# A change to a kernel

A Trainium2 kernel in raw Bass. Each change is traced through the code before it is run; then its result is given, and at the end why.

## The kernel

This version passes the check below. Parts that the changes do not touch are left out, as marked.

~~~python
from contextlib import ExitStack
import numpy as np
import concourse.bass as bass
from concourse import mybir
F32 = mybir.dt.float32
F32R = mybir.dt.float32r
I32 = mybir.dt.int32
ACT = mybir.ActivationFunctionType
ALU = mybir.AluOpType
AX_X = mybir.AxisListType.X
B, S, D = 16, 128, 128
E, F = 8, 512
NE = E + 1
FC = F // 128
SLOTS = NE * FC
TB = 4
NT = B // TB
N = TB * S
H, DH = 16, 8
SCALE = float(np.float32(1.0) / np.sqrt(DH).astype(np.float32))
LANGS, RANK = 4, 16
NEG = -1.0e30
GI, GJ = 4, 4
# ... lines 24 to 27 left out
HALVES = 2
# ... lines 29 to 33 left out
for _f in range(NT):
    if _f < 2:
        FIRST_AUX.append((("bias", "setup")[_f], 0, 0))
    if _f:
# ... lines 38 to 43 stand in the diff
LATER_SLOT = {3: 0, 5: 1, 9: 2, 11: 3, 13: 4}
ACT_SLOT = {7: 1, 10: 2}
SPLIT_SLOT = 8
def build(nc, a, out):
    with ExitStack() as ctx:
        def sb(name, shape, dt=F32):
            return ctx.enter_context(nc.sbuf_tensor(name, shape, dt))
        def sem(name):
            return ctx.enter_context(nc.semaphore(name))
        def dram(name, shape):
            return nc.dram_tensor(name, shape, F32, kind="Internal").ap()
        q_rows = dram("q_rows", (ROW_MASK, GI, B * S))
        k_rows = dram("k_rows", (ROW_MASK + 1, GI, B * S))
        mask_row = dram("mask_row", (B, S))
# ... lines 58 to 65 stand in the diff
        one_minus = sb("one_minus", [128, B])
        gates = sb("gates", [128, NE, B])
# ... lines 68 to 76 stand in the diff
        lora_b_nat = sb("lora_b_nat", [128, LANGS, RANK])
        lora_a_t = sb("lora_a_t", [128, 64])
        lora_b_t = sb("lora_b_t", [64, D])
        embed = sb("embed", [LANGS, D])
        lang_i = sb("lang_i", [64, B], I32)
        lang_f = sb("lang_f", [64, B])
        lang_of = sb("lang_of", [64, 2])
        lang_sel = sb("lang_sel", [64, B])
        lang_one = sb("lang_one", [LANGS, B])
        len_i = sb("len_i", [B, 1], I32)
        len_f = sb("len_f", [B, 1])
# ... lines 88 to 93 stand in the diff
        x1_lo = sb("x1_lo", [128, NT, N], F32R)
        act_p = [sb(f"act_p{n}", [128, N]) for n in range(3)]
        act_hi = [sb(f"act_hi{n}", [128, N], F32R) for n in range(3)]
        act_lo = [sb(f"act_lo{n}", [128, N], F32R) for n in range(3)]
        xg = sb("xg", [128, TB, S])
        xg_hi = [sb(f"xg_hi{n}", [128, N], F32R) for n in range(3)]
        xg_lo = [sb(f"xg_lo{n}", [128, N], F32R) for n in range(3)]
        x_in = sb("x_in", [128, TB, D])
        side_in = sb("side_in", [128, TB, D])
        lap_zy = sb("lap_zy", [128, TB, S])
        dif_a = sb("dif_a", [128, TB, D])
# ... lines 105 to 112 left out
        b_diag = stage[:, 0:2 * D].rearrange("p (k d) -> p k d", k=2)
        b_cols = stage[:, 2 * D:4 * D].rearrange("p (k d) -> p k d", k=2)
        b_sum = stage[:, 4 * D:5 * D]
        x3_t = side_in
        x3_stage = lap_zy
        low_sel = dif_a[0:64]
        one_sel = dif_b[0:LANGS]
        v_stage = stage[:, 0:TB * H * VW].rearrange("p (b h w) -> p b h w", b=TB, h=H)
        phase1 = ExitStack()
        def sb1(name, shape, dt=F32):
            return phase1.enter_context(nc.sbuf_tensor(name, shape, dt))
# ... lines 124 to 127 left out
        def sb2(name, shape, dt=F32):
            return phase2.enter_context(nc.sbuf_tensor(name, shape, dt))
# ... lines 130 to 134 left out
        for tiles, constant in ((k_blocks, 0.0), (q_plain, 1.0), (q_blocks, 0.0), (k_plain, 1.0)):
            for tile in tiles:
                end += int(np.prod(tile.shape[1:]))
# ... lines 138 to 140 left out
        neg_max = [sb2(f"neg_max{n}", [128, 2, H]) for n in range(2)]
        max_rows = [sb2(f"max_rows{n}", [2 * H, S]) for n in range(2)]
        self_arg = [sb2(f"self_arg{n}", [128, H]) for n in range(2)]
        self_exp = [sb2(f"self_exp{n}", [128, H]) for n in range(4)]
        probs_t = [sb2(f"probs_t{n}", [128, GJ, S]) for n in range(4)]
        v_prev = [sb2(f"v_prev{n}", [128, PAIR, H, VW]) for n in range(2)]
        v_self = [sb2(f"v_self{n}", [128, PAIR, H, DH]) for n in range(2)]
        x3_nat = [sb2(f"x3_nat{n}", [128, PAIR, D]) for n in range(2)]
        v_blocks = [sb2(f"v_blocks{n}", [128, GI * V_STEP]) for n in range(2)]
        pv_own = [sb2(f"pv_own{n}", [128, HALVES, S]) for n in range(2)]
        v_self_w = [sb2(f"v_self_w{n}", [128, H, DH]) for n in range(2)]
        denom = [sb2(f"denom{n}", [128, H]) for n in range(2)]
        rdenom = [sb2(f"rdenom{n}", [128, H]) for n in range(2)]
        numer = [sb2(f"numer{n}", [128, H, DH]) for n in range(2)]
        attn = [sb2(f"attn{n}", [128, H, DH]) for n in range(2)]
# ... lines 156 to 163 left out
        aux_ps = phase1p.enter_context(bank("aux_ps"))
        phase1p.close()
        s_ps = [ctx.enter_context(bank(f"s_ps{n}")) for n in range(2)]
        st_ps = [ctx.enter_context(bank(f"st_ps{n}")) for n in range(2)]
# ... lines 168 to 174 stand in the diff
        w_loaded = [sem(f"w_loaded{n}") for n in range(3)]
        w_hi_done, w_lo_done = sem("w_hi_done"), sem("w_lo_done")
        gate_loaded, gates_ready = sem("gate_loaded"), sem("gates_ready")
        self_summed = sem("self_summed")
# ... lines 179 to 182 left out
        dve_step = sem("dve_step")
        lap_ready = sem("lap_ready")
        dif_ready = sem("dif_ready")
        aux_written, aux_rounded, aux_drained = sem("aux_written"), sem("aux_rounded"), sem("aux_drained")
# ... lines 187 to 190 left out
        xg_made, xg_rounded, xg_ready = sem("xg_made"), sem("xg_rounded"), sem("xg_ready")
# ... lines 192 to 215 left out
        attn_done = sem("attn_done")
        attn_turned, attn_copied = sem("attn_turned"), sem("attn_copied")
        out_written, out_ready = sem("out_written"), sem("out_ready")
        out_stored = [sem(f"out_stored{n}") for n in range(2)]
# ... lines 220 to 227 stand in the diff
            e, k = divmod(w, 3)
            src = (a["L1_cond_" + "W" + "gud"[k]][e] if e < E else a["L1_cond_" + "S" + "gud"[k]])
            return src.rearrange("(c p) d -> p c d", p=128) if k == 2 else src
        def part_raw(w):
            t = w_raw[w % 3][:]
            return t.rearrange("p (c d) -> p c d", c=FC) if w % 3 == 2 else t
# ... lines 234 to 251 left out
        def wait(eng, semaphore, value):
            if not isinstance(value, int) or value > 0:
                eng.wait_ge(semaphore, value)
        block = ctx.enter_context(nc.Block())
        @block.sync
        def _(sp):
            def load_part(w):
                if w >= 3:
                    sp.wait_ge(w_lo_done, w - 2)
                sp.dma_start(part_raw(w), part_src(w)).then_inc(w_loaded[w % 3], 16)
# ... lines 262 to 265 left out
            def load_side(f):
                if f:
                    sp.wait_ge(aux_written, aux_of("side", f - 1) + 1)
                sp.dma_start(side_in[:], blockwise(a["fside_BxSxS_0"][TB * f:TB * f + TB])).then_inc(side_loaded, 16)
            def store_rows(dst, tok, places):
                of_place = dst[0:ROW_MASK].rearrange("(j s r) i n -> j s (r i) n", j=GJ, s=3)
# ... lines 272 to 275 left out
            def later_stores(t, n):
                sp.wait_ge(aux_drained, n + 3)
                store_rows(k_rows, bass.ds(t * N, N), K_SLOTS)
                sp.wait_ge(aux_drained, n + 4)
                sp.dma_start(blockwise(v_prev_d[bass.ds(t * TB, TB)]),
                             v_stage.rearrange("p b h w -> p b (h w)")).then_inc(later_stored, 16)
# ... lines 282 to 293 stand in the diff
                    kind, f, b = step
                    n = aux_of(*step)
                    if kind == "diffuse" and f + 1 < NT:
                        load_x(f + 1)
                    if kind == "query":
                        sp.wait_ge(aux_drained, n + 1)
# ... lines 300 to 302 left out
                    if kind == "natural":
                        sp.wait_ge(aux_drained, n + 1)
# ... lines 305 to 309 left out
            sp.dma_start(k_rows[ROW_MASK:], mask_row.rearrange("b s -> (b s)").unsqueeze(0).unsqueeze(0)
                         .to_broadcast([1, GI, B * S])).then_inc(later_stored, 16)
            with sp.Fori(1, NT) as t:
                later_stores(t - 1, (t - 1) * len(LATER_AUX) + N_FIRST)
            def load_blocks(dst, src, tok, semaphore):
                for j in range(GJ):
                    r = slice(3 * DH * j, 3 * DH * (j + 1))
                    sp.dma_start(dst[r, :, j].bitcast(F32), src[r, :, tok]).then_inc(semaphore, 16)
            def load_first(p, m):
                tok = bass.ds(p * PAIR * S, PAIR * S)
                load_blocks(k_blocks[m % 2], k_rows, tok, first_loaded[m % 2])
                sp.dma_start(k_blocks[m % 2][ROW_MASK:ROW_MASK + 1].rearrange("p i j n -> p (i j) n").bitcast(F32),
                             mask_row.rearrange("b s -> (b s)").unsqueeze(0).unsqueeze(0)[:, :, tok]
                             .to_broadcast([1, H, PAIR * S])).then_inc(first_loaded[m % 2], 16)
# ... lines 324 to 356 left out
            for m in range(2):
                sp.dma_start(q_blocks[m][ROW_MASK:ROW_MASK + 1].rearrange("p i j n -> p (i j) n").bitcast(F32),
                             k_plain[m][127:128, 0:1].bitcast(F32).to_broadcast([1, H, PAIR * S])).then_inc(ones_placed, 16)
# ... lines 360 to 378 left out
        def _(pe):
            mm, turn = nc.tensor.matmul, nc.tensor.transpose
            def three(dst, w_h, w_l, x_h, x_l, start=True, stop=True):
                mm(dst, w_h, x_h, start=start, stop=False)
                mm(dst, w_h, x_l, start=False, stop=False)
                return mm(dst, w_l, x_h, start=False, stop=stop)
            def diffuse(f):
                pe.wait_ge(dif_ready, f + 1)
# ... lines 387 to 393 stand in the diff
                n = aux_of(kind, f, b)
                pe.wait_ge(aux_drained, n)
                if kind == "diffuse":
                    diffuse(f)
                elif kind == "bias":
                    pe.wait_ge(cols_spread, 1)
# ... lines 400 to 412 stand in the diff
                        pe.wait_ge(proj_ready, 2)
                    three(aux_ps[:], w_qkv_h[:, 0], w_qkv_l[:, 0], in_hi[:], in_lo[:]).then_inc(aux_written, 1)
                else:
                    tok = slice(b * S, (b + 1) * S)
                    three(aux_ps[:, 0:3 * D], in_hi[:, tok], in_lo[:, tok], w_qkv_h[:].rearrange("p k d -> p (k d)"),
                          w_qkv_l[:].rearrange("p k d -> p (k d)")).then_inc(aux_written, 1)
            def later_step(m, t):
                pe.wait_ge(aux_drained, t * len(LATER_AUX) + N_FIRST + m)
                kind = LATER_AUX[m]
                if kind == "lora_a":
                    pe.wait_ge(acc_drained, t + 1)
                    last = mm(aux_ps[0:64, :], lora_a_t[:], x1[:, t].rearrange("p b s -> p (b s)"), start=True, stop=True)
                elif kind == "lora_b":
                    mm(aux_ps[:], lora_b_t[:], low_sel.rearrange("p b s -> p (b s)"), start=True, stop=False)
                    last = mm(aux_ps[:], embed[:], one_sel.rearrange("p b s -> p (b s)"), start=False, stop=True)
                elif kind == "key":
                    pe.wait_ge(in_lo_ready, t + 1)
                    last = three(aux_ps[:], w_qkv_h[:, 1], w_qkv_l[:, 1], in_hi[:], in_lo[:])
                elif kind == "value":
                    for b in range(TB):
                        tok = slice(b * S, (b + 1) * S)
# ... lines 434 to 440 stand in the diff
                chunk = slice(c * 128, (c + 1) * 128)
                if isinstance(t, int) and c == 0:
                    pe.wait_ge(w_lo_done, 3 * e + 1)
                wait(pe, silu_done, t * SLOTS + k - 2)
                three(g_ps[k % 3][:], w_hi[:, e, 0, chunk], w_lo[:, e, 0, chunk], x1_hi[:, t], x1_lo[:, t])\
                    .then_inc(g_written, 1)
            def up_product(t, k):
                e, c = divmod(k, FC)
                chunk = slice(c * 128, (c + 1) * 128)
                if c == 0:
                    if isinstance(t, int):
                        pe.wait_ge(w_lo_done, 3 * e + 2)
                    pe.wait_ge(xg_ready, t * NE + e + 1)
                wait(pe, prod_done, t * SLOTS + k - 2)
                three(u_ps[k % 3][:], w_hi[:, e, 1, chunk], w_lo[:, e, 1, chunk], xg_hi[e % 3][:], xg_lo[e % 3][:])\
                    .then_inc(u_written, 1)
            def down_product(t, k):
                e, c = divmod(k, FC)
# ... lines 459 to 461 left out
                if k == 0:
                    wait(pe, acc_drained, t)
                pe.wait_ge(act_lo_done, t * SLOTS + k + 1)
# ... lines 465 to 475 stand in the diff
                for step in first_at(k):
                    first_step(*step)
                if k >= 2:
                    down_product(0, k - 2)
            with pe.Fori(1, NT) as t:
                for k in range(SLOTS):
                    gate_product(t, k)
# ... lines 483 to 489 left out
            def half(n):
                return slice(n % 2 * S, (n % 2 + 1) * S)
            def scores(b, n, i):
                if i == 0:
                    pe.wait_ge(first_loaded[n // 2 % 2], loaded(b, n, 6))
                wait(pe, max_done, b * GI + i - 1)
                mm(s_ps[i % 2][:], q_plain[n // 2 % 2][0:ROW_MASK + 1, i, half(n)],
                   k_blocks[n // 2 % 2][0:ROW_MASK + 1, i, :, half(n)], start=True, stop=True).then_inc(s_written, 1)
# ... lines 498 to 504 stand in the diff
                    pe.wait_ge(second_loaded[n // 2 % 2], loaded(b, n, 5))
                    pe.wait_ge(max_placed[n % 2], placed(b, n))
                wait(pe, exp_done, b * GI + i - 1)
                mm(st_ps[i % 2][:], k_plain[n // 2 % 2][0:ROW_MAX + 2, i, half(n)],
                   q_blocks[n // 2 % 2][0:ROW_MAX + 2, i, :, half(n)], start=True, stop=True).then_inc(st_written, 1)
            def weigh(b, n, i):
# ... lines 511 to 516 left out
                mm(pv_ps[i // 2][:], v_blocks[n % 2][:, window:window + 128], probs_t[i][:].rearrange("p j s -> p (j s)"),
                   start=(i % 2 == 0), stop=(i % 2 == 1)).then_inc(pv_written, 1)
            def turn_pv(b, n):
                for taken in pv_taken:
# ... lines 521 to 531 stand in the diff
            def body(b, n, first=False, s_next=True, turn_next=True):
                if turn_next:
                    turn_max(b + 1, n + 1)
                for i in range(GI):
# ... lines 536 to 560 left out
            pe.wait_ge(aux_drained, LAST_STEP)
# ... lines 562 to 566 left out
            pe.wait_ge(aux_drained, LAST_STEP + 1)
            pe.wait_ge(ones_placed, 32)
            body(0, 0, first=True)
            pe.wait_ge(aux_drained, LAST_STEP + 3)
            body(1, 1)
            pe.wait_ge(aux_drained, LAST_STEP + 4)
# ... lines 573 to 577 left out
            weigh(B - 1, B - 1, GI - 1)
            turn_pv(B - 1, B - 1)
            turn_attn(B - 1, B - 1)
            project(B - 1, B - 1)
# ... lines 582 to 595 stand in the diff
            def first_step(kind, f, b):
                n = aux_of(kind, f, b)
                if kind in ("natural", "setup", "bias"):
                    return
                act.wait_ge(aux_written, n + 1)
                if kind == "diffuse":
                    activation(x1_hi[:, f], aux_ps[:], ACT.Identity)
                    activation(x1[:, f].rearrange("p b s -> p (b s)"), aux_ps[:], ACT.Identity).then_inc(aux_rounded, 1)
                elif kind == "side":
                    activation(in_hi[:], aux_ps[:], ACT.Identity).then_inc(aux_rounded, 1)
                else:
                    wait(act, rows_stored, 48 * f)
                    activation(rows_hi[:], aux_ps[:], ACT.Identity, bias=cols[:, 0:1]).then_inc(aux_rounded, 1)
            def later_step(m, t):
                n = t * len(LATER_AUX) + N_FIRST + m
                if LATER_AUX[m] == "lora_b":
                    act.wait_ge(aux_drained, n + 1)
                    activation(in_hi[:], x3_t[:].rearrange("p b s -> p (b s)"), ACT.Identity).then_inc(in_rounded, 1)
                elif LATER_AUX[m] == "key":
                    act.wait_ge(aux_written, n + 1)
                    act.wait_ge(rows_stored, t * 48 + 48 * NT)
                    activation(rows_hi[:], aux_ps[:], ACT.Identity, bias=cols[:, 1:2]).then_inc(aux_rounded, 1)
            def silu(t, k):
                wait(act, act_lo_done, t * SLOTS + k - 2)
                act.wait_ge(g_written, t * SLOTS + k + 1)
                activation(act_p[k % 3][:], g_ps[k % 3][:], ACT.Silu).then_inc(silu_done, 1)
# ... lines 622 to 625 left out
            def round_xg(t, e):
                wait(act, u_written, t * SLOTS + (e - 3) * FC + FC)
                act.wait_ge(xg_made, t * NE + e + 1)
                activation(xg_hi[e % 3][:], xg[:].rearrange("p b s -> p (b s)"), ACT.Identity).then_inc(xg_rounded, 1)
            split_part(0)
            split_part(1)
# ... lines 632 to 651 stand in the diff
                activation(w_qkv_h[:, 1:3], w_raw4[:, 1:3], ACT.Identity).then_inc(proj_hi, 1)
            for k in range(SLOTS):
                e, c = divmod(k, FC)
                for step in first_at(k - 1):
# ... lines 656 to 659 left out
                if e + 1 < NE and c < 3:
                    split_part(3 * (e + 1) + c)
# ... lines 662 to 665 left out
            with act.Fori(1, NT) as t:
                for k in range(SLOTS):
                    e, c = divmod(k, FC)
# ... lines 669 to 677 left out
            def copy_max(b, n):
# ... lines 679 to 681 left out
                activation(max_rows[n % 2][:], max_ps[0:2 * H, 0:S], ACT.Identity).then_inc(max_copied, 1)
# ... lines 683 to 689 left out
            def take_first(b, n):
                act.wait_ge(pv_written, b * GI + 2)
                wait(act, pv_turned, b - 1)
                for j in range(GJ):
                    rows = slice(32 * j, 32 * j + 32)
                    last = activation(pv_own[n % 2][rows, 0], pv_ps[0][rows, j * S:(j + 1) * S], ACT.Identity)
                last.then_inc(pv_taken[0], 1)
            def copy_attn(b, n):
                act.wait_ge(attn_turned, b + 1)
                activation(attn_t[n % 2][:], out_ps[:, 2 * D:3 * D], ACT.Identity).then_inc(attn_copied, 1)
# ... lines 700 to 723 left out
        def _(dve):
            tt, stt, ts = nc.vector.tensor_tensor, nc.vector.scalar_tensor_tensor, nc.vector.tensor_scalar
            steps = [0]
            def chain(ins):
                steps[0] += 1
                ins.then_inc(dve_step, 1)
                dve.wait_ge(dve_step, steps[0])
            def over_s(z):
                return z.unsqueeze(2).to_broadcast([z.shape[0], TB, S])
            def diffuse_ops(f):
                x = x_in
                z = z_all[:, :, TB * f:TB * f + TB]
                def ready():
                    dve.wait_ge(x_loaded, 16 * (f + 1))
# ... lines 738 to 749 stand in the diff
                ]
            def first_step(kind, f, b):
                n = aux_of(kind, f, b)
                if kind == "natural":
                    m = TB * f + b
                    dve.wait_ge(aux_written, n + 1)
# ... lines 756 to 762 stand in the diff
                    tt(b_sum, aux_ps[:, 0:D], bias_nat[:, 0], ALU.add).then_inc(bias_done, 1)
                    tt(bias_kp[:], aux_ps[:, 2 * D:3 * D], bias_nat[:, 1], ALU.add).then_inc(bias_done, 1)
                    dve.wait_ge(bias_done, 2)
# ... lines 766 to 773 stand in the diff
                if kind == "setup":
                    dve.wait_ge(aux_written, n + 1)
                    nc.vector.tensor_copy(lora_a_t[:], aux_ps[:, 0:64])
                    nc.vector.tensor_copy(lora_b_t[:], aux_ps[0:64, 128:256]).then_inc(aux_drained, 1)
                    return
                dve.wait_ge(aux_rounded, rounded_of(kind, f))
                if kind == "diffuse":
                    tt(x1_lo[:, f], aux_ps[:], x1_hi[:, f].bitcast(F32), ALU.subtract).then_inc(aux_drained, 1)
                elif kind == "side":
                    tt(in_lo[:], aux_ps[:], in_hi[:].bitcast(F32), ALU.subtract).then_inc(aux_drained, 1)
                else:
                    stt(rows_lo[:], aux_ps[:], cols[:, 0:1], rows_hi[:].bitcast(F32), ALU.add, ALU.subtract)\
                        .then_inc(aux_drained, 1)
            def sum_self(f, b):
                m = TB * f + b
                dve.wait_ge(prod_made, m + 1)
                nc.vector.tensor_reduce(self_score[:, m].rearrange("p (i j) -> p i j", i=GI),
                                        qk_prod[b % 2][:].rearrange("p (j r i) -> p i j r", i=GI, j=GJ),
                                        AX_X, ALU.add).then_inc(self_summed, 1)
            def later_step(m, t):
                n = t * len(LATER_AUX) + N_FIRST + m
                kind = LATER_AUX[m]
                flat = x3_t[:].rearrange("p b s -> p (b s)")
                if kind != "key":
                    dve.wait_ge(aux_written, n + 1)
                if kind == "lora_a":
                    nc.vector.tensor_copy(one_sel, over_s(lang_one[:, bass.ds(t * TB, TB)]))
                    tt(low_sel, aux_ps[0:64].rearrange("p (b s) -> p b s", b=TB),
                       over_s(lang_sel[:, bass.ds(t * TB, TB)]), ALU.mult).then_inc(aux_drained, 1)
                elif kind == "lora_b":
                    tt(flat, x1[:, t].rearrange("p b s -> p (b s)"), aux_ps[:], ALU.add).then_inc(aux_drained, 1)
                elif kind == "key":
                    dve.wait_ge(aux_rounded, t + N_ROUNDED + 1)
                    stt(rows_lo[:], aux_ps[:], cols[:, 1:2], rows_hi[:].bitcast(F32), ALU.add, ALU.subtract)\
                        .then_inc(aux_drained, 1)
                elif kind == "value":
                    dve.wait_ge(ones_set, 1)
                    dve.wait_ge(later_stored, t * 32 + 16)
                    tt(v_stage[:, :, :, 0:DH], aux_ps[:].rearrange("p (b h r) -> p b h r", b=TB, r=DH),
                       bias_nat[:, 2].rearrange("p (h r) -> p h r", r=DH).unsqueeze(1).to_broadcast([128, TB, H, DH]),
# ... lines 814 to 820 stand in the diff
            def product(t, k):
                dve.wait_ge(u_written, t * SLOTS + k + 1)
                dve.wait_ge(silu_done, t * SLOTS + k + 1)
                tt(act_p[k % 3][:], act_p[k % 3][:], u_ps[k % 3][:], ALU.mult).then_inc(prod_done, 1)
            def split_act(t, k):
                dve.wait_ge(act_hi_done, t * SLOTS + k + 1)
                tt(act_lo[k % 3][:], act_p[k % 3][:], act_hi[k % 3][:].bitcast(F32), ALU.subtract).then_inc(act_lo_done, 1)
            def add_experts(t):
# ... lines 829 to 835 stand in the diff
            chain(ts(one_minus[:], shared_b[:], -1.0, 1.0, ALU.mult, ALU.add))
            tt(gates[:, 0:E], probs_b[:].rearrange("p (b e) -> p e b", e=E),
# ... lines 838 to 843 stand in the diff
                chain(nc.vector.tensor_copy(lang_f[:], lang_i[:]))
                ts(lang_sel[:], lang_f[:], lang_of[:, 0:1], None, ALU.is_equal)
                ts(lang_one[:], lang_f[0:LANGS], lang_of[0:LANGS, 1:2], None, ALU.is_equal)
                ts(mask_sb[:], key_pos[:], len_f[:, 0:1], NEG, ALU.is_ge, ALU.mult).then_inc(mask_ready, 1)
                dve.wait_ge(proj_hi, 2)
                nc.vector.tensor_copy(b_cols, cols[:, 2:4].unsqueeze(2).to_broadcast([128, 2, D])).then_inc(cols_spread, 1)
                stt(w_qkv_l[:, 0], w_raw4[:, 0], SCALE, w_qkv_h[:, 0].bitcast(F32), ALU.mult, ALU.subtract).then_inc(proj_ready, 1)
                tt(w_qkv_l[:, 1:3], w_raw4[:, 1:3], w_qkv_h[:, 1:3].bitcast(F32), ALU.subtract).then_inc(proj_ready, 1)
            pre = {}
            for f in range(1, NT):
                for n, op in enumerate(diffuse_ops(f)):
# ... lines 855 to 886 left out
            def split_max(b, n):
                own = self_score[:, b].rearrange("p (i j) -> p i j", i=GI)
                part = neg_max[n % 2][:].rearrange("p c (i j) -> p c i j", i=GI)
                dve.wait_ge(max_done, b * GI + GI)
                tt(max_all[n % 2][:], max_key[n % 2][:], own, ALU.max).then_inc(small_step, 1)
                wait(dve, max_turned, b - 1)
                dve.wait_ge(small_step, b * 2 + 1)
                ts(part[:, 0].bitcast(F32R), max_all[n % 2][:], -1.0, None, ALU.mult).then_inc(small_step, 1)
                wait(dve, self_exp_done, b - 1)
                tt(self_arg[n % 2][:].rearrange("p (I j c) -> p I c j", I=HALVES, j=GJ),
                   self_score[:, b].rearrange("p (I c j) -> p I c j", I=HALVES, j=GJ),
                   max_all[n % 2][:].rearrange("p (I c) j -> p I c j", I=HALVES), ALU.subtract).then_inc(self_arg_ready, 1)
                dve.wait_ge(small_step, b * 2 + 2)
                stt(part[:, 1], max_all[n % 2][:], -1.0, part[:, 0], ALU.mult, ALU.subtract).then_inc(max_split, 1)
            def take_second(b, n):
                dve.wait_ge(pv_written, b * GI + GI)
                for j in range(GJ):
                    rows = slice(32 * j, 32 * j + 32)
                    last = nc.vector.tensor_copy(pv_own[n % 2][rows, 1], pv_ps[1][rows, j * S:(j + 1) * S])
                last.then_inc(pv_taken[1], 1)
            def normalise(b, n):
                pv = out_ps[:, 0:H * VROW].rearrange("p (h w) -> p h w", w=VROW)
                dve.wait_ge(pv_turned, b + 1)
                dve.wait_ge(self_exp_done, b + 1)
                tt(denom[n % 2][:], pv[:, :, DH], self_exp[n % 4][:], ALU.add).then_inc(norm_step, 1)
                dve.wait_ge(self_weighted, b + 1)
                tt(numer[n % 2][:], pv[:, :, 0:DH], v_self_w[n % 2][:], ALU.add).then_inc(norm_step, 1)
# ... lines 914 to 916 left out
                tt(attn[n % 2][:], numer[n % 2][:], rdenom[n % 2][:].unsqueeze(2).to_broadcast([128, H, DH]),
                   ALU.mult).then_inc(attn_done, 1)
            def make_out(b, n):
                dve.wait_ge(out_written, b + 1)
                x = x3_nat[n // 2 % 2][:, n % 2]
                tt(x, out_ps[:, 3 * D:4 * D], x, ALU.add).then_inc(out_ready, 1)
# ... lines 923 to 960 left out
        def _(pool):
            tt = nc.gpsimd.tensor_tensor
            def over_s(z):
                return z.unsqueeze(2).to_broadcast([z.shape[0], TB, S])
# ... lines 965 to 971 stand in the diff
                tt(w_lo[:, w // 3, w % 3], w_raw[w % 3][:], w_hi[:, w // 3, w % 3].bitcast(F32), ALU.subtract)\
                    .then_inc(w_lo_done, 1)
            def gate_x(t, e):
                wait(pool, xg_ready, t * NE + e)
                tt(xg[:], x1[:, t], over_s(gates[:, e, bass.ds(t * TB, TB)]), ALU.mult).then_inc(xg_made, 1)
            def split_xg(t, e):
                pool.wait_ge(xg_rounded, t * NE + e + 1)
                tt(xg_lo[e % 3][:], xg[:].rearrange("p b s -> p (b s)"), xg_hi[e % 3][:].bitcast(F32), ALU.subtract)\
                    .then_inc(xg_ready, 1)
            def multiply_self(f, b):
                m = TB * f + b
# ... lines 983 to 997 stand in the diff
                    gate_x(0, e + 1)
                if e + 1 < NE and c < 3:
                    split_part(3 * (e + 1) + c)
                if e + 1 < NE and c == 2:
                    split_xg(0, e + 1)
# ... lines 1003 to 1008 left out
            with pool.Fori(1, NT - 1) as t:
                for e in range(NE):
                    gate_x(t, e)
                    split_xg(t, e)
            for e in range(NE):
                gate_x(NT - 1, e)
                split_xg(NT - 1, e)
                for tile, constant, experts in FILLS:
                    if e == min(experts + 2, NE - 1):
                        pool.wait_ge(down_done, SLOTS * (NT - 1) + experts * FC)
                        nc.gpsimd.memset(tile[:].bitcast(F32), constant).then_inc(blocks_filled, 1)
            def place_max(b, n):
                for c in range(2):
                    pool.dma_start(q_blocks[n // 2 % 2][ROW_MAX + c:ROW_MAX + c + 1, :, :, n % 2 * S:(n % 2 + 1) * S]
                                   .rearrange("p i j s -> p (i j) s").bitcast(F32),
                                   max_rows[n % 2][c * H:(c + 1) * H]).then_inc(max_placed[n % 2], 16)
            def place_values(b, n):
                for half in range(HALVES):
                    to = v_blocks[n % 2][:, 2 * half * V_STEP:2 * (half + 1) * V_STEP].rearrange("p (c x) -> p c x", c=HALVES)
                    nc.gpsimd.tensor_copy(to[:, :, 0:128].rearrange("p c (j y) -> p j c y", j=GJ)[:, :, :, 0:VW],
                                          v_prev[n // 2 % 2][:, n % 2, half * H // 2:(half + 1) * H // 2]
                                          .rearrange("p (j c) w -> p j c w", j=GJ)).then_inc(v_placed, 1)
            def weigh_self(b, n, place_next):
# ... lines 1032 to 1037 left out
                tt(v_self_w[n % 2][:], v_self[n // 2 % 2][:, n % 2], self_exp[n % 4][:].unsqueeze(2).to_broadcast([128, H, DH]),
                   ALU.mult).then_inc(self_weighted, 1)
# ... lines 1040 to 1050 left out
            body(0, 0)
            body(1, 1)
            with pool.Fori(0, B // TB - 1) as g:
                for n in range(2, TB + 2):
# ... lines 1055 to 1065 stand in the diff
        lap[s, s] = -2.0
        lap[abs(s - 1), s] += 1.0
        lap[S - 1 - abs(S - 2 - s), s] += 1.0
    lang_of = np.zeros((LANGS * RANK, 2), np.float32)
# ... lines 1070 to 1077 stand in the diff
def laid_out(name, value):
    rows = value.shape[:-1]
    if name in ("L3_cond_Wq", "L3_cond_Wk", "L3_cond_bq", "L3_cond_bk"):
        return np.moveaxis(value.reshape(*rows, GI, GJ, DH), -3, -1).reshape(value.shape)
    if name in ("L3_cond_Wv", "L3_cond_bv"):
        return value.reshape(*rows, HALVES, GI // HALVES, GJ, DH).swapaxes(-3, -2).reshape(value.shape)
    if name == "L3_cond_Wo":
        return value.reshape(HALVES, GI // HALVES, GJ, DH, D).swapaxes(1, 2).reshape(value.shape)
    return value
def kernel(**inputs):
    import concourse.bacc as bacc
# ... lines 1089 to 1096 stand in the diff
    build(nc, args, out)
    result = run_bass_kernel_spmd(nc, [arrays], core_ids=[0])
    return result.results[0]["out"]
~~~

## The check

Each version is built for the chip and then run in the instruction-level simulator with its race detector on. The run must end, and the outputs must be finite and agree with the reference within bounds. A version can fail by a data race, a semaphore race, a deadlock, NaN or inf, wrong values, a read of memory that it has not written, or a refusal by the build. The simulator fills memory that was never written with NaN and refuses most reads of bytes that still belong to an earlier tile. The race detector takes semaphore waits and drains, with what follows from them, as order. Queue order serves between TensorE's matmuls and transposes, except in the row-tile case below; on another engine it does not order a compute instruction's write after an earlier compute instruction's read, whatever the distance. It also counts as data races, when nothing orders them, two engines on one PSUM bank and 32-partition quadrant, reads included; two matmuls from different row tiles of one tiling mode into one bank and quadrant; and two Pool instructions in which different Q7 cores both read or both write the same 16 partitions, the cores being counted from each operand's start partition. A wait on an engine's compute instruction covers its earlier compute instructions. Most reads of SBUF or PSUM bytes last written under another tensor's name are refused, padding included.

## Change 1, to the kernel above

~~~diff
--- before.py
+++ after.py
@@ -38,6 +38,7 @@
         FIRST_AUX.append(("diffuse", _f, 0))
     FIRST_AUX += [("side", _f, 0), ("query", _f, 0)] + [("natural", _f, b) for b in range(TB)]
 FIRST_AUX_SLOT = 4
+AHEAD = 3
 LAST_AUX = {(0, 1): 2, (0, 3): 3, (1, 1): 4}
 N_FIRST = 1 + len(FIRST_AUX)
 LATER_AUX = ["lora_a", "lora_b", "key", "value", "x_natural"]
@@ -58,8 +59,8 @@
         v_prev_d = dram("v_prev_d", (B, S, H * VW))
         v_self_d = dram("v_self_d", (B, S, D))
         x3_d = dram("x3_d", (B, S, D))
-        ident = sb("ident", [128, 128])
-        lap_t = sb("lap_t", [128, 128])
+        squares = sb("squares", [128, 2, 128])
+        ident, lap_t = squares[:, 0], squares[:, 1]
         z_all = sb("z_all", [128, 3, B])
         probs_b = sb("probs_b", [128, B * E])
         shared_b = sb("shared_b", [128, B])
@@ -68,9 +69,8 @@
         w_raw4 = sb("w_raw4", [128, 4, D])
         w_qkv_h = sb("w_qkv_h", [128, 3, D], F32R)
         w_qkv_l = sb("w_qkv_l", [128, 3, D], F32R)
-        bias_nat = sb("bias_nat", [128, 3, D])
+        bias_nat = sb("bias_nat", [128, 4, D])
         bias_kp = sb("bias_kp", [128, D])
-        bo_b = sb("bo_b", [128, D])
         cols = sb("cols", [128, 4])
         z_own = sb("z_own", [128, B])
         lora_a_nat = sb("lora_a_nat", [64, D])
@@ -88,6 +88,7 @@
         key_pos = sb("key_pos", [B, S])
         mask_sb = sb("mask_sb", [B, S])
         self_score = sb("self_score", [128, B, H])
+        warm = sb("warm", [128, 2])
         w_raw = [sb(f"w_raw{n}", [128, F]) for n in range(3)]
         x1 = sb("x1", [128, NT, TB, S])
         x1_hi = sb("x1_hi", [128, NT, N], F32R)
@@ -168,7 +169,8 @@
         pv_ps = [ctx.enter_context(bank(f"pv_ps{n}")) for n in range(2)]
         out_ps = ctx.enter_context(bank("out_ps"))
         max_ps = ctx.enter_context(bank("max_ps"))
-        diff_loaded = sem("diff_loaded")
+        squares_loaded, z_loaded = sem("squares_loaded"), sem("z_loaded")
+        warm_set = sem("warm_set")
         small_loaded = sem("small_loaded")
         x_loaded = sem("x_loaded")
         side_loaded = sem("side_loaded")
@@ -220,8 +222,7 @@
         small_step, norm_step = sem("small_step"), sem("norm_step")
         self_arg_ready = sem("self_arg_ready")
         bias_done = sem("bias_done")
-        N_DIFF = 5
-        N_SMALL = 17
+        N_SMALL = 10
         def vec(ap, p):
             return ap.unsqueeze(0).to_broadcast([p, ap.shape[0]])
         def part_src(w):
@@ -282,12 +283,27 @@
                 sp.wait_ge(aux_drained, n + 5)
                 sp.dma_start(blockwise(x3_d[bass.ds(t * TB, TB)]), x3_stage[:]).then_inc(later_stored, 16)
             load_x(0)
+            sp.dma_start(squares[:], a["squares"].rearrange("k p s -> p k s")).then_inc(squares_loaded, 16)
             for w in range(3):
                 load_part(w)
+            def small(dst, src):
+                sp.dma_start(dst, src).then_inc(small_loaded, 16)
+            small(w_raw4[:], a["w_proj"].rearrange("k p d -> p k d"))
+            small(bias_nat[:].rearrange("p k d -> p (k d)"), vec(a["b_proj"], 128))
+            small(cols[:, 2:4], a["b_in"])
+            small(lora_a_nat[:], a["L2_cond_lora_A"].rearrange("l r d -> (l r) d"))
+            small(lora_b_nat[:], a["L2_cond_lora_B"].rearrange("l d r -> d l r"))
+            small(embed[:], a["L2_cond_lang_embed"])
+            small(lang_i[:], vec(a["itok_B_0_3"], 64))
+            small(lang_of[:], a["lang_of"])
+            small(len_i[:], a["itok_B_18_1004"].unsqueeze(1))
+            small(key_pos[:], a["key_pos"])
             load_side(0)
+            for w in range(3, 3 + AHEAD):
+                load_part(w)
             load_x(1)
             for k in range(SLOTS):
-                e, c = divmod(k, FC)
+                e, c = divmod(k + AHEAD, FC)
                 if e + 1 < NE and c < 3:
                     load_part(3 * (e + 1) + c)
                 for step in first_at(k - 1):
@@ -387,7 +403,7 @@
                 pe.wait_ge(lap_ready, f + 1)
                 for b in range(TB):
                     dst = aux_ps[:, b * S:(b + 1) * S]
-                    mm(dst, dif_a[:, b], ident[:], start=True, stop=False)
+                    mm(dst, dif_a[:, b], ident, start=True, stop=False)
                     last = mm(dst, x_in[:, b], lap_zy[:, b], start=False, stop=True)
                 last.then_inc(aux_written, 1)
             def first_step(kind, f, b):
@@ -400,13 +416,13 @@
                     mm(aux_ps[:, 0:2 * D], b_cols[:, 0], w_raw4[:, 0:2].rearrange("p k d -> p (k d)"), start=True, stop=True)
                     mm(aux_ps[:, 2 * D:3 * D], b_cols[:, 1], w_raw4[:, 1], start=True, stop=True).then_inc(aux_written, 1)
                 elif kind == "setup":
-                    turn(aux_ps[:, 0:64], lora_a_nat[:], ident[0:64, 0:64])
-                    turn(aux_ps[0:64, 128:256], lora_b_nat[:].rearrange("p l r -> p (l r)"), ident[:])\
+                    turn(aux_ps[:, 0:64], lora_a_nat[:], squares[0:64, 0, 0:64])
+                    turn(aux_ps[0:64, 128:256], lora_b_nat[:].rearrange("p l r -> p (l r)"), ident)\
                         .then_inc(aux_written, 1)
                 elif kind == "side":
                     pe.wait_ge(side_loaded, 16 * (f + 1))
                     for c in range(TB):
-                        last = turn(aux_ps[:, c * S:(c + 1) * S], side_in[:, c], ident[:])
+                        last = turn(aux_ps[:, c * S:(c + 1) * S], side_in[:, c], ident)
                     last.then_inc(aux_written, 1)
                 elif kind == "query":
                     if f == 0:
@@ -434,7 +450,7 @@
                         last = three(aux_ps[:, tok], in_hi[:, tok], in_lo[:, tok], w_qkv_h[:, 2], w_qkv_l[:, 2])
                 else:
                     for b in range(TB):
-                        last = turn(aux_ps[:, b * S:(b + 1) * S], x3_t[:, b], ident[:])
+                        last = turn(aux_ps[:, b * S:(b + 1) * S], x3_t[:, b], ident)
                 last.then_inc(aux_written, 1)
             def gate_product(t, k):
                 e, c = divmod(k, FC)
@@ -465,11 +481,14 @@
                 last = three(acc_ps[:], w_hi[:, e, 2, chunk], w_lo[:, e, 2, chunk], act_hi[k % 3][:], act_lo[k % 3][:],
                              start=(k == 0), stop=(k == SLOTS - 1))
                 last.then_inc(down_done, 1)
-            pe.wait_ge(diff_loaded, 16 * N_DIFF)
+            pe.wait_ge(squares_loaded, 16)
             diffuse(0)
             pe.wait_ge(aux_drained, 1)
+            for k in range(3):
+                gate_product(0, k)
             for k in range(SLOTS):
-                gate_product(0, k)
+                if k >= 3:
+                    gate_product(0, k)
                 up_product(0, k)
                 if k == FIRST_AUX_SLOT - 1:
                     pe.wait_ge(small_loaded, 16 * N_SMALL)
@@ -498,7 +517,7 @@
             def turn_max(b, n):
                 pe.wait_ge(max_split, b + 1)
                 wait(pe, max_copied, b)
-                turn(max_ps[0:2 * H, 0:S], neg_max[n % 2][:].rearrange("p c h -> p (c h)"), ident[:])\
+                turn(max_ps[0:2 * H, 0:S], neg_max[n % 2][:].rearrange("p c h -> p (c h)"), ident)\
                     .then_inc(max_turned, 1)
             def scores_t(b, n, i):
                 if i == 0:
@@ -521,11 +540,11 @@
                     pe.wait_ge(taken, b + 1)
                 wait(pe, out_ready, b)
                 for half in range(HALVES):
-                    last = turn(out_ps[:, half * D:(half + 1) * D], pv_own[n % 2][:, half], ident[:])
+                    last = turn(out_ps[:, half * D:(half + 1) * D], pv_own[n % 2][:, half], ident)
                 last.then_inc(pv_turned, 1)
             def turn_attn(b, n):
                 pe.wait_ge(attn_done, b + 1)
-                turn(out_ps[:, 2 * D:3 * D], attn[n % 2][:].rearrange("p h r -> p (h r)"), ident[:]).then_inc(attn_turned, 1)
+                turn(out_ps[:, 2 * D:3 * D], attn[n % 2][:].rearrange("p h r -> p (h r)"), ident).then_inc(attn_turned, 1)
             def project(b, n):
                 pe.wait_ge(attn_copied, b + 1)
                 mm(out_ps[:, 3 * D:4 * D], attn_t[n % 2][:], w_raw4[:, 3], start=True, stop=True).then_inc(out_written, 1)
@@ -582,14 +601,13 @@
         @block.scalar
         def _(act):
             activation = nc.scalar.activation
-            def small(dst, src, semaphore=small_loaded):
+            def small(dst, src, semaphore):
                 act.dma_start(dst, src).then_inc(semaphore, 16)
-            for n, z in enumerate(("condB_zX", "condB_zY", "condB_zR")):
-                small(z_all[:, n], vec(a[z], 128), diff_loaded)
-            small(lap_t[:], a["lap_t"], diff_loaded)
-            small(ident[:], a["ident"], diff_loaded)
+            small(z_all[:].rearrange("p k b -> p (k b)"), vec(a["z"], 128), z_loaded)
             small(probs_b[:], a["fside_Bx8_0"].rearrange("b e -> (b e)").unsqueeze(0).to_broadcast([128, B * E]), gate_loaded)
             small(shared_b[:], vec(a["condB_sharedgateprob"], 128), gate_loaded)
+            act.wait_ge(warm_set, 1)
+            activation(warm[:, 1:2], warm[:, 0:1], ACT.Silu)
             def split_part(w):
                 act.wait_ge(w_loaded[w % 3], 16 * (w // 3 + 1))
                 activation(w_hi[:, w // 3, w % 3], w_raw[w % 3][:], ACT.Identity).then_inc(w_hi_done, 1)
@@ -632,20 +650,6 @@
             first_step("diffuse", 0, 0)
             round_xg(0, 0)
             split_part(2)
-            for n, w in enumerate("qkvo"):
-                small(w_raw4[:, n], a["L3_cond_W" + w])
-            for n, v in enumerate(("bq", "bk", "bv")):
-                small(bias_nat[:, n], vec(a["L3_cond_" + v], 128))
-            small(bo_b[:], vec(a["L3_cond_bo"], 128))
-            small(cols[:, 2:3], a["L3_cond_b_self"].rearrange("a b d -> d (a b)"))
-            small(cols[:, 3:4], a["L3_cond_b_prev"].rearrange("a b d -> d (a b)"))
-            small(lora_a_nat[:], a["L2_cond_lora_A"].rearrange("l r d -> (l r) d"))
-            small(lora_b_nat[:], a["L2_cond_lora_B"].rearrange("l d r -> d l r"))
-            small(embed[:], a["L2_cond_lang_embed"])
-            small(lang_i[:], vec(a["itok_B_0_3"], 64))
-            small(lang_of[:], a["lang_of"])
-            small(len_i[:], a["itok_B_18_1004"].unsqueeze(1))
-            small(key_pos[:], a["key_pos"])
             def round_projections():
                 act.wait_ge(small_loaded, 16 * N_SMALL)
                 activation(w_qkv_h[:, 0], w_raw4[:, 0], ACT.Identity, scale=SCALE).then_inc(proj_hi, 1)
@@ -738,12 +742,16 @@
                     if f:
                         dve.wait_ge(aux_written, aux_of("diffuse", f - 1) + 1)
                     chain(tt(dif_a[:, :, 1:D - 1], x[:, :, 0:D - 2], x[:, :, 2:D], ALU.add))
+                def scale():
+                    if f == 0:
+                        dve.wait_ge(z_loaded, 16)
+                    chain(tt(dif_a[:], dif_a[:], over_s(z[:, 0]), ALU.mult))
                 return [
                     ready,
                     lambda: chain(ts(dif_a[:, :, 0:D:D - 1], x[:, :, 1:D - 1:D - 3], 2.0, None, ALU.mult)),
                     lambda: chain(stt(dif_a[:], x[:], -2.0, dif_a[:], ALU.mult, ALU.add)),
-                    lambda: chain(tt(dif_a[:], dif_a[:], over_s(z[:, 0]), ALU.mult)),
                     lambda: chain(stt(dif_b[:], x[:], 1.0, x[:], ALU.subtract, ALU.mult)),
+                    scale,
                     lambda: chain(tt(dif_b[:], dif_b[:], over_s(z[:, 2]), ALU.mult)),
                     lambda: chain(tt(dif_a[:], dif_a[:], dif_b[:], ALU.subtract)),
                     lambda: tt(dif_a[:], dif_a[:], x[:], ALU.add).then_inc(dif_ready, 1),
@@ -756,7 +764,7 @@
                     wait(dve, self_stored[b % 2], 16 * (m // 2))
                     wait(dve, prod_made, m - 1)
                     tt(stage[:, b % 2 * 3 * D:(b % 2 + 1) * 3 * D], aux_ps[:, 0:3 * D],
-                       bias_nat[:].rearrange("p k d -> p (k d)"), ALU.add).then_inc(aux_drained, 1)
+                       bias_nat[:, 0:3].rearrange("p k d -> p (k d)"), ALU.add).then_inc(aux_drained, 1)
                     return
                 if kind == "bias":
                     dve.wait_ge(aux_written, n + 1)
@@ -766,8 +774,8 @@
                     ts(bias_nat[:, 0], b_sum, SCALE, None, ALU.mult).then_inc(bias_done, 1)
                     tt(bias_nat[:, 1], aux_ps[:, D:2 * D], bias_nat[:, 1], ALU.add).then_inc(bias_done, 1)
                     dve.wait_ge(bias_done, 4)
-                    tt(b_diag[:, 0], bias_nat[:, 0], ident[:], ALU.mult).then_inc(bias_done, 1)
-                    tt(b_diag[:, 1], bias_kp[:], ident[:], ALU.mult).then_inc(bias_done, 1)
+                    tt(b_diag[:, 0], bias_nat[:, 0], ident, ALU.mult).then_inc(bias_done, 1)
+                    tt(b_diag[:, 1], bias_kp[:], ident, ALU.mult).then_inc(bias_done, 1)
                     dve.wait_ge(bias_done, 6)
                     nc.vector.tensor_reduce(cols[:, 0:2], b_diag, AX_X, ALU.add).then_inc(aux_drained, 1)
                     return
@@ -814,7 +822,7 @@
                        ALU.add).then_inc(aux_drained, 1)
                 else:
                     tt(x3_stage[:], aux_ps[:].rearrange("p (b s) -> p b s", b=TB),
-                       bo_b[:].unsqueeze(1).to_broadcast([128, TB, D]), ALU.add).then_inc(aux_drained, 1)
+                       bias_nat[:, 3].unsqueeze(1).to_broadcast([128, TB, D]), ALU.add).then_inc(aux_drained, 1)
             def split_input(t):
                 dve.wait_ge(in_rounded, t + 1)
                 tt(in_lo[:], x3_t[:].rearrange("p b s -> p (b s)"), in_hi[:].bitcast(F32), ALU.subtract).then_inc(in_lo_ready, 1)
@@ -829,7 +837,7 @@
                 dve.wait_ge(down_done, t * SLOTS + SLOTS)
                 x = x1[:, t].rearrange("p b s -> p (b s)")
                 tt(x, x, acc_ps[:], ALU.add).then_inc(acc_drained, 1)
-            dve.wait_ge(diff_loaded, 16 * N_DIFF)
+            nc.vector.memset(warm[:], 0.0).then_inc(warm_set, 1)
             for op in diffuse_ops(0):
                 op()
             dve.wait_ge(gate_loaded, 32)
@@ -838,6 +846,11 @@
                one_minus[:].unsqueeze(1).to_broadcast([128, E, B]), ALU.mult).then_inc(gates_ready, 1)
             nc.vector.tensor_copy(gates[:, E], shared_b[:]).then_inc(gates_ready, 1)
             first_step("diffuse", 0, 0)
+            flat = xg[:].rearrange("p b s -> p (b s)")
+            dve.wait_ge(gates_ready, 2)
+            tt(xg[:], x1[:, 0], over_s(gates[:, 0, 0:TB]), ALU.mult).then_inc(xg_made, 1)
+            dve.wait_ge(xg_rounded, 1)
+            tt(xg_lo[0][:], flat, xg_hi[0][:].bitcast(F32), ALU.subtract).then_inc(xg_ready, 1)
             def small_work():
                 dve.wait_ge(small_loaded, 16 * N_SMALL)
                 nc.vector.tensor_copy(len_f[:], len_i[:])
@@ -965,7 +978,7 @@
             def scale_lap(f):
                 if f:
                     pool.wait_ge(aux_written, aux_of("diffuse", f - 1) + 1)
-                tt(lap_zy[:], lap_t[:].unsqueeze(1).to_broadcast([128, TB, S]),
+                tt(lap_zy[:], lap_t.unsqueeze(1).to_broadcast([128, TB, S]),
                    over_s(z_all[:, 1, TB * f:TB * f + TB]), ALU.mult).then_inc(lap_ready, 1)
             def split_part(w):
                 pool.wait_ge(w_hi_done, w + 1)
@@ -983,15 +996,14 @@
                 pool.wait_ge(aux_drained, aux_of("natural", f, b) + 1)
                 wait(pool, self_summed, m - 1)
                 tt(qk_prod[b % 2][:], nat[b % 2][:, 0], nat[b % 2][:, 1], ALU.mult).then_inc(prod_made, 1)
-            pool.wait_ge(diff_loaded, 16 * N_DIFF)
+            pool.wait_ge(squares_loaded, 16)
+            pool.wait_ge(z_loaded, 16)
             scale_lap(0)
             split_part(0)
             split_part(1)
             pool.wait_ge(gates_ready, 2)
+            split_part(2)
             pool.wait_ge(aux_drained, 1)
-            gate_x(0, 0)
-            split_xg(0, 0)
-            split_part(2)
             for k in range(SLOTS):
                 e, c = divmod(k, FC)
                 if e + 1 < NE and c == 1:
@@ -1055,11 +1067,20 @@
                     body(g * TB + n, n)
             for b in range(B - 2, B):
                 body(b, b % TB, turn_next=b + 1 < B)
-INPUTS = ["x", "condB_zX", "condB_zY", "condB_zR", "fside_Bx8_0", "condB_sharedgateprob", "itok_B_0_3",
-          "fside_BxSxS_0", "itok_B_18_1004", "L1_cond_Wg", "L1_cond_Wu", "L1_cond_Wd", "L1_cond_Sg", "L1_cond_Su",
-          "L1_cond_Sd", "L2_cond_lora_A", "L2_cond_lora_B", "L2_cond_lang_embed", "L3_cond_Wq", "L3_cond_bq",
-          "L3_cond_Wk", "L3_cond_bk", "L3_cond_Wv", "L3_cond_bv", "L3_cond_Wo", "L3_cond_bo", "L3_cond_b_prev",
-          "L3_cond_b_self"]
+def flat_inputs(inputs):
+    stacked = {
+        "z": ("condB_zX", "condB_zY", "condB_zR"),
+        "w_proj": ("L3_cond_Wq", "L3_cond_Wk", "L3_cond_Wv", "L3_cond_Wo"),
+        "b_proj": ("L3_cond_bq", "L3_cond_bk", "L3_cond_bv", "L3_cond_bo"),
+        "b_in": ("L3_cond_b_self", "L3_cond_b_prev"),
+    }
+    arrays = {name: laid_out(name, np.asarray(value)) for name, value in inputs.items()}
+    for name, parts in stacked.items():
+        arrays[name] = np.stack([arrays.pop(part) for part in parts])
+    for name in ("z", "b_proj"):
+        arrays[name] = arrays[name].reshape(-1)
+    arrays["b_in"] = arrays["b_in"].reshape(2, D).T
+    return arrays
 def shape_constants():
     lap = np.zeros((S, S), np.float32)
     for s in range(S):
@@ -1070,8 +1091,7 @@
     lang_of[:, 0] = np.arange(LANGS * RANK) // RANK
     lang_of[:, 1] = np.arange(LANGS * RANK)
     return {
-        "ident": np.eye(128, dtype=np.float32),
-        "lap_t": lap,
+        "squares": np.stack([np.eye(128, dtype=np.float32), lap]),
         "lang_of": lang_of,
         "key_pos": np.tile(np.arange(S, dtype=np.float32), (B, 1)),
     }
@@ -1089,8 +1109,8 @@
     from concourse.bass_utils import run_bass_kernel_spmd
     nc = bacc.Bacc("TRN2", target_bir_lowering=False, num_devices=1)
     arrays, args = {}, {}
-    for name, value in [(n, inputs[n]) for n in INPUTS] + list(shape_constants().items()):
-        value = np.ascontiguousarray(laid_out(name, np.asarray(value)))
+    for name, value in {**flat_inputs(inputs), **shape_constants()}.items():
+        value = np.ascontiguousarray(value)
         arrays[f"in_{name}"] = value
         args[name] = nc.dram_tensor(f"in_{name}", value.shape, mybir.dt.from_np(value.dtype), kind="ExternalInput").ap()
     out = nc.dram_tensor("out", (B, S, D), F32, kind="ExternalOutput").ap()
~~~

### Trace

1. Hunks in order.
- `AHEAD = 3` is new. `ident` and `lap_t` become views of `squares` [128,2,128]. `bias_nat` grows to 4 rows and `bo_b` goes. `warm` [128,2] is new.
- `diff_loaded` splits into `squares_loaded` and `z_loaded`; `warm_set` is new; `N_SMALL` becomes 10.
- SP: loads `squares`, the small tensors, and parts 3 to 5 early; its loop uses `k + AHEAD`.
- PE: `ident` views; waits `squares_loaded`; three gate products come first.
- ACT: one z load, a warm-up Silu, the small loads removed.
- DVE: `scale` moves one op later and waits for z; bias slices; `warm` memset; the first `xg` and `xg_lo[0]` are now made here.
- Pool: new waits; `gate_x(0, 0)` and `split_xg(0, 0)` removed; `split_part(2)` comes earlier.
- Host: stacked inputs.

2. Views and space. `squares[:, 0]` is [128,128] with partitions in dim 0, and `squares[0:64, 0, 0:64]` is [64,64]. `lap_t.unsqueeze(1)` broadcasts to [128,4,128]. `squares` takes 1024 bytes per partition, as the two old tensors did. `bias_nat` gains 512 bytes and `bo_b` gives back 512. `warm` adds 8 bytes before padding. The total cannot be formed from the printed lines, and growth is tiny.

3. Small loads. Does the count match? `w_raw4`, `bias_nat`, `cols`, `lora_a_nat`, `lora_b_nat`, `embed`, `lang_i`, `lang_of`, `len_i`, `key_pos` make ten DMAs of 16, so 160 equals `16 * N_SMALL`. PE, ACT and DVE each wait for the whole sum, so no partial count is trusted. The Trainium skill's DMA page warns that only the full increment means that all data landed; 160 is the full sum. Count closes.

4. Shapes of the stacked arrays. `z` is 3×16 flattened to 48, broadcast to [128,48], matching `z_all` as `p (k b)` in order X, Y, R. `b_proj` has 4×128 = 512 values in order q, k, v, o, so `bias_nat[:, 3]` is bo. `b_in` reshapes to (2,128), transposed to (128,2): column 0 is b_self and column 1 b_prev, as `cols[:, 2]` and `cols[:, 3]` were. `laid_out` runs on each part before stacking, under its original name, so the permutations of q, k, v and Wo survive. `natural` slices `bias_nat[:, 0:3]`, 384 columns against `aux_ps[:, 0:384]`. `flat_inputs` passes every given input rather than a list; whether there are extra ones is not printed, and an unused one would merely be an unread tensor.

5. Who orders `squares`? PE waits `squares_loaded` 16 before `diffuse(0)`; Pool waits it before `scale_lap(0)`. DVE has no wait of its own, yet reads `ident` in `bias`. Is that a race? The DVE step begins with `dve.wait_ge(aux_written, n + 1)`, whose increment is a later PE matmul than the PE wait on 16. The DMA is thereby ordered before the DVE read. Closed by that wait.

6. Who orders `z_all`? Pool waits `z_loaded` 16. On DVE the first reader is now `scale`, with `dve.wait_ge(z_loaded, 16)` at f = 0. The next reader is `over_s(z[:, 2])`, after it in the list. The list still has 8 entries, so any indexing by position keeps its length. `scale` chains on the `dif_a` write two entries earlier, and the intervening `dif_b` op also chains, so each `dve_step` wait covers its predecessor. Arithmetic is unchanged.

7. Warm-up. The DVE memset writes both columns and increments `warm_set`; ACT waits 1, reads column 0, and writes column 1. DVE waits for nothing before it, so ACT cannot block there.

8. The moved `xg`. DVE runs `first_step("diffuse", 0, 0)`, which waits `aux_rounded` 1; that increment is on the ACT write of `x1[:, 0]`. `gates_ready` 2 closes the write-to-read on `gates`. DVE writes `xg`, so `xg_made` = 1; ACT `round_xg(0, 0)` waits 1 (its `u_written` target is negative), so `xg_rounded` = 1; DVE waits 1 and writes `xg_lo[0]`, so `xg_ready` = 1. Pool's first `gate_x` is e = 1, with `wait(pool, xg_ready, 1)`, so it overwrites `xg` only after both readers. Its increment makes `xg_made` 2. Trip e = 8 waits 8, and t = 1, e = 0 waits 9, so counts still agree.

9. Two engines now increment `xg_made` and `xg_ready`. Could Pool's increment meet ACT's wait for 1? Pool's comes after `xg_ready` 1, which follows `xg_rounded` 1, which follows ACT's wait. For PE's wait on `xg_ready` 1, Pool's first increment is also ordered behind DVE's. That order is carried by waits and not by queue position.

10. Startup cycle. PE diffuse → ACT first step → DVE drain → DVE `xg` → ACT `round_xg` → ACT `split_part(2)` gives `w_hi_done` 3 → Pool `split_part(2)` gives `w_lo_done` 3. Pool needs only `gates_ready` 2 before it, which DVE gives before `first_step`. Nothing in this chain waits for parts 3 to 5, so SP's `load_part(3)`, `(4)`, `(5)` on `w_lo_done` 1, 2, 3 all proceed. Both `load_side(0)` and the small loads are issued before them.

11. SP loop. At k = 0 `divmod(3, 4)` = (0,3), no load. k = 1 gives (1,0): part 6, waiting for 4. Part 3 is split in slot 0 by ACT and Pool. k = 13 gives (4,0): part 15, waiting for 13, meaning part 12, split in slot 12. k = 27 gives (7,2): part 26, the last; k = 29 gives e = 8, none. Parts 3 to 26 each load once. Can the tighter lead of one slot deadlock? SP at k blocks on slot k-1 of ACT and Pool before doing `first_at(k - 1)`. ACT slot k-1 does `first_at(k - 2)`, which SP has served. `rows_stored` and `self_stored` waits look back further. Pool's `multiply_self` placement is in left-out lines, but its slot k-1 split precedes the tail of that slot. Reuse of `w_raw` is covered by `w - 2`.

12. PE gate products. k = 0, 1, 2 write `g_ps[0..2]` with `silu_done` targets -2, -1, 0, so none waits. They come after `aux_drained` 1, hence `x1_hi` and `x1_lo` exist, and `w_lo_done` 1 covers part 0. k = 3 waits `silu_done` 1 before reusing bank 0; k = 35 waits 33. ACT reads a finished bank while PE writes another, so banks stay apart.

13. Weighing. No fault is found. The riskiest new access is DVE's `xg` beside Pool's next `gate_x`, closed by `wait(pool, xg_ready, t * NE + e)`; the next is SP's tighter prefetch. Residual doubt lies in left-out Pool lines and unlisted inputs. The forecast is a pass.

Verdict before the run: it passes the check (chance of passing: 83 in 100).

### Result

The version passed the check.

## Why change 1 passed

A near version failed with a data race:

~~~text
RaceCondition: Single-core race (core 0)
READ(gates) without proper synchronization with prior op WRITE(gates) which is DVE instruction #11, but this READ is only synchronized with DVE instructions through #10.
Prior Instruction I-3197 : DVE TensorTensor wait:S[dve_step]>=8 out=[dt.float32@gates_set:[[144, 128], [1, 128]]] in=[dt.float32@probs_b_set:[[128, 128], [1, 8], [8, 16]], dt.float32@one_minus_set:[[16, 128], [0, 8], [1, 16]]] op=AluOpType.mult  update:S[gates_ready]++1
[cut]
~~~

From that version to this one:

~~~diff
--- before.py
+++ after.py
@@ -848,4 +848,5 @@
             first_step("diffuse", 0, 0)
             flat = xg[:].rearrange("p b s -> p (b s)")
+            dve.wait_ge(gates_ready, 2)
             tt(xg[:], x1[:, 0], over_s(gates[:, 0, 0:TB]), ALU.mult).then_inc(xg_made, 1)
             dve.wait_ge(xg_rounded, 1)
~~~

The most exposed new access is the DVE product that now makes the first `xg`. It reads `gates[:, 0, 0:TB]`, which DVE wrote shortly before. `dve.wait_ge(gates_ready, 2)` keeps it right: each of the two `gates` writes increments `gates_ready` by 1, so 2 covers both.

The near version lacks only that line. Its message names the write of `gates` as DVE instruction #11 and says the read is synchronized through #10. The count agrees: the `warm` memset is #1, seven chained ops of `diffuse_ops(0)` are #2 to #8, the `dif_ready` op is #9, `one_minus` is #10 and the first `gates` write is #11. `chain` waits for `one_minus` only. The `aux_rounded` wait in `first_step` reaches back through ACT and PE to `dif_ready`, which is #9. The unprinted reader is likely the `xg` product.

In the kernel before the change Pool made this product, behind `pool.wait_ge(gates_ready, 2)`.

The deciding rule is the message's and the check's: waits count as order. The Trainium skill's VectorE page likewise says the DRAIN does not make a same-engine read after write safe. That page also measured one intervening DVE op as removing the stale read, and two stand between here; what the near version does on a chip is not run.

The trace in hindsight. The forecast was right. Step 8 decided it: `gates_ready` 2 orders the moved read of `gates`, exactly the line the near version lacks. Step 13 ranked another access, `xg` against Pool's next `gate_x`, as the riskiest.

Step 10 is false in "Pool needs only `gates_ready` 2 before it": Pool also waits `squares_loaded` 16 and `z_loaded` 16, then `w_hi_done` 1 and 2 for parts 0 and 1. None of these depends on parts 3 to 5, so its conclusion stands.

Step 11's deadlock argument rested partly on left-out Pool, ACT and SP lines. The pass settles that doubt, and the doubt about unlisted inputs in step 4, for the simulator only.

To carry over. When an op moves from another engine to the engine that wrote its operand, check that the wait which guarded the old read is repeated there: on VectorE, program order alone does not order a read after a write.
